# Deeper software pipeline for the raw-Bass attention and batch-norm kernel: re-staged slots, finer loads, six uneven stores, PE warm-up and a shorter final affine

A Trainium2 kernel in raw Bass, reviewed for correctness before it was run.

## The reference

~~~python
import numpy as np
import jax
import jax.numpy as jnp
def _softmax(x, axis=-1):
    return jax.nn.softmax(x, axis=axis)
def _gelu(x):
    return jax.nn.gelu(x, approximate=True)
def _silu(x):
    return jax.nn.silu(x)
def _sigmoid(x):
    return jax.nn.sigmoid(x)
def _layernorm(x, axis=-1, eps=1e-05):
    m = jnp.mean(x, axis=axis, keepdims=True)
    v = jnp.var(x, axis=axis, keepdims=True)
    return (x - m) / jnp.sqrt(v + eps)
def _scatter_add(tgt, idx, src, axis=0):
    return tgt.at[idx].add(src)
def _segment_sum(src, seg, n):
    return jax.ops.segment_sum(src, seg, n)
kernel_name = 'mk_conv_seq_d1_conv_nchw512_r4_563306'
def setup_inputs(seed: int=0):
    np.random.seed(seed)
    _w = jnp.asarray
    def _rec_inputs():
        import jax
        import jax.numpy as jnp
        _gk = jax.random.key(seed)
        x = -0.000125 + 0.9999 * jax.random.normal(jax.random.fold_in(_gk, 1), (16, 128, 16, 16), jnp.float32)
        return x
    x = _rec_inputs()
    def _L0_conv_setup():
        import jax, jax.numpy as jnp
        import numpy as np
        B, C, H, W, HEADS = (16, 128, 16, 16, 8)
        EPS = 1e-05
        key = jax.random.key(seed)
        ks = jax.random.split(key, 5)
        s = C ** (-0.5)
        return {'x': jax.random.normal(ks[0], (B, C, H, W), dtype=jnp.float32), 'Wq': jax.random.normal(ks[1], (C, C), dtype=jnp.float32) * s, 'Wk': jax.random.normal(ks[2], (C, C), dtype=jnp.float32) * s, 'Wv': jax.random.normal(ks[3], (C, C), dtype=jnp.float32) * s, 'Wo': jax.random.normal(ks[4], (C, C), dtype=jnp.float32) * s, 'gamma': jnp.ones((C,), dtype=jnp.float32), 'beta': jnp.zeros((C,), dtype=jnp.float32)}
    _L0_conv_all = _L0_conv_setup()
    _L0_conv_in = {k: v for k, v in _L0_conv_all.items() if k in ('Wq', 'Wk', 'Wv', 'Wo', 'gamma', 'beta')}
    del _L0_conv_all
    return {'x': x, 'L0_conv_Wq': _L0_conv_in['Wq'], 'L0_conv_Wk': _L0_conv_in['Wk'], 'L0_conv_Wv': _L0_conv_in['Wv'], 'L0_conv_Wo': _L0_conv_in['Wo'], 'L0_conv_gamma': _L0_conv_in['gamma'], 'L0_conv_beta': _L0_conv_in['beta']}
def reference(x, L0_conv_Wq, L0_conv_Wk, L0_conv_Wv, L0_conv_Wo, L0_conv_gamma, L0_conv_beta):
    import jax
    import jax.numpy as jnp
    def _L0_conv_ref(x, Wq, Wk, Wv, Wo, gamma, beta):
        import jax, jax.numpy as jnp
        import numpy as np
        B, C, H, W, HEADS = (16, 128, 16, 16, 8)
        EPS = 1e-05
        Bb, Cc, Hh, Ww = x.shape
        d = Cc // HEADS
        n = Hh * Ww
        def proj(Wt):
            return jnp.einsum('oc,bchw->bohw', Wt, x).reshape(Bb, HEADS, d, n)
        q = proj(Wq)
        k = proj(Wk)
        v = proj(Wv)
        k = jax.nn.softmax(k, axis=-2)
        context = jnp.einsum('bhdn,bhen->bhde', k, v)
        out = jnp.einsum('bhdn,bhde->bhen', q, context)
        out = out.reshape(Bb, Cc, Hh, Ww)
        out = jnp.einsum('oc,bchw->bohw', Wo, out)
        y = out + x
        mean = jnp.mean(y, axis=(0, 2, 3), keepdims=True)
        var = jnp.var(y, axis=(0, 2, 3), keepdims=True)
        yn = (y - mean) * jax.lax.rsqrt(var + EPS)
        return yn * gamma[None, :, None, None] + beta[None, :, None, None]
    def _gn(v, G=32, eps=1e-05):
        B_, C_, H_, W_ = v.shape
        g = v.reshape(B_, G, C_ // G, H_, W_)
        m = jnp.mean(g, axis=(2, 3, 4), keepdims=True)
        s = jnp.var(g, axis=(2, 3, 4), keepdims=True)
        return ((g - m) / jnp.sqrt(s + eps)).reshape(v.shape)
    def _ln_c(v, eps=1e-06):
        m = jnp.mean(v, axis=1, keepdims=True)
        s = jnp.var(v, axis=1, keepdims=True)
        return (v - m) / jnp.sqrt(s + eps)
    def _ln_t(v, eps=1e-05):
        m = jnp.mean(v, axis=-1, keepdims=True)
        s = jnp.var(v, axis=-1, keepdims=True)
        return (v - m) / jnp.sqrt(s + eps)
    def _to_tokens(v):
        B_, C_, H_, W_ = v.shape
        return v.reshape(B_, C_, H_ * W_).transpose(0, 2, 1)
    def _from_tokens(t, like):
        B_, C_, H_, W_ = like.shape
        return t.transpose(0, 2, 1).reshape(B_, C_, H_, W_)
    x = _L0_conv_ref(x, L0_conv_Wq, L0_conv_Wk, L0_conv_Wv, L0_conv_Wo, L0_conv_gamma, L0_conv_beta)
    return x
_drawn_inputs = setup_inputs
def setup_inputs(seed=0):
    import zlib
    import numpy as np
    out = dict(_drawn_inputs(seed))
    spreads = {'L0_conv_gamma': (1.0, 0.2), 'L0_conv_beta': (0.0, 0.1)}
    factors = {}
    for name, (base, spread) in spreads.items():
        noise = np.random.default_rng([zlib.crc32(name.encode()), seed]).standard_normal(out[name].shape)
        drawn = base * np.exp(spread * noise) if base else spread * noise
        out[name] = jnp.asarray(drawn.astype(out[name].dtype))
    for name, factor in factors.items():
        out[name] = (out[name] * factor).astype(out[name].dtype)
    return out
~~~

## The kernel before

This version passed the check below.

~~~python
from contextlib import ExitStack
import concourse.bass as bass
from concourse import mybir
ALU = mybir.AluOpType
ACT = mybir.ActivationFunctionType
AX = mybir.AxisListType
F32 = mybir.dt.float32
F32R = mybir.dt.float32r
BF16 = mybir.dt.bfloat16
B = 16
C = 128
N = 256
HEADS = 8
D = C // HEADS
CH = N // 128
PAIRS = B // 2
PN = 2 * N
EPS = 1e-5
def attention_batchnorm(nc: bass.Bass, x, w, affine, out):
    with ExitStack() as ctx:
        def sb(name, shape, dt=F32):
            return ctx.enter_context(nc.sbuf_tensor(name, shape, dt))
        def ps(name, shape, dt=F32):
            return ctx.enter_context(nc.psum_tensor(name, shape, dt))
        def sem(name):
            return ctx.enter_context(nc.semaphore(name))
        w_sb = sb("w_sb", [C, 4 * C])
        wkv = w_sb[:, 0:2 * C]
        wq = w_sb[:, 2 * C:3 * C]
        woT = w_sb[:, 3 * C:4 * C]
        wkv_hi = sb("wkv_hi", [C, 2 * C], F32R)
        wkv_lo = sb("wkv_lo", [C, 2 * C], F32R)
        head_mask = sb("head_mask", [C, C])
        identity = sb("identity", [C, 2, C], BF16)
        gamma_beta = sb("gamma_beta", [C, 2])
        x_sb = sb("x_sb", [C, PAIRS, PN])
        y_sb = sb("y_sb", [C, PAIRS, PN])
        x_hi = sb("x_hi", [C, PAIRS, PN], F32R)
        x_lo = sb("x_lo", [C, PAIRS, PN], F32R)
        k_max = sb("k_max", [128, PAIRS, 2 * CH * HEADS])
        probs = sb("probs", [128, PAIRS, 2 * CH, C])
        k_sum = sb("k_sum", [128, PAIRS, 2 * CH * HEADS])
        k_inv = sb("k_inv", [128, PAIRS, 2 * CH * HEADS])
        v_sb = sb("v_sb", [128, PAIRS, 2 * CH, C])
        ct_sb = sb("ct_sb", [C, PAIRS, 2, C])
        u_sb = sb("u_sb", [C, PAIRS, 2 * C])
        a_hi = sb("a_hi", [C, PAIRS, 2 * C], F32R)
        a_lo = sb("a_lo", [C, PAIRS, 2 * C], F32R)
        stats = sb("stats", [C, PAIRS * 6])
        mean_var = sb("mean_var", [C, 2])
        var_eps = sb("var_eps", [C, 1])
        std = sb("std", [C, 1])
        rstd = sb("rstd", [C, 1])
        scale = sb("scale", [C, 1])
        mean_scale = sb("mean_scale", [C, 1])
        shift = sb("shift", [C, 1])
        kv_ps = ps("kv_ps", [128, 2, 2 * CH, 2 * C])
        ct_ps = ps("ct_ps", [C, 512])
        u_ps = ps("u_ps", [C, 512])
        a_ps = ps("a_ps", [C, 512])
        y_ps = ps("y_ps", [C, PN])
        w_landed = sem("w_landed")
        affine_landed = sem("affine_landed")
        x_landed = [sem(f"x_landed{i}") for i in range(4)]
        mask_zeroed = sem("mask_zeroed")
        consts_ready = sem("consts_ready")
        w_hi_ready = sem("w_hi_ready")
        w_lo_ready = sem("w_lo_ready")
        x_hi_ready = sem("x_hi_ready")
        x_lo_ready = sem("x_lo_ready")
        kv_ready = sem("kv_ready")
        max_ready = sem("max_ready")
        shift_ready = sem("shift_ready")
        exp_ready = sem("exp_ready")
        sum_ready = sem("sum_ready")
        inv_ready = sem("inv_ready")
        probs_ready = sem("probs_ready")
        v_ready = sem("v_ready")
        ct_ready = sem("ct_ready")
        ct_masked = sem("ct_masked")
        u_ready = sem("u_ready")
        u_copied = sem("u_copied")
        a_ready = sem("a_ready")
        a_hi_ready = sem("a_hi_ready")
        a_lo_ready = sem("a_lo_ready")
        y_ready = sem("y_ready")
        y_copied = sem("y_copied")
        y_counted = sem("y_counted")
        final_step = sem("final_step")
        std_ready = sem("std_ready")
        affine_ready = sem("affine_ready")
        out_by_vector = sem("out_by_vector")
        out_by_scalar = sem("out_by_scalar")
        stored = sem("stored")
        PIECES = [(0, 1), (1, 2), (2, 4), (4, 8)]
        x_view = x_sb[:, :, :].rearrange("c p (b n) -> c (p b) n", n=N)
        y_view = y_sb[:, :, :].rearrange("c p (b n) -> c (p b) n", n=N)
        LAST_OF_VECTOR = {0: 1, 1: 2, 3: 3, 4: 4, 6: 5}
        LAST_OF_SCALAR = {2: 1, 5: 2, 7: 3}
        def run_slots(*stages):
            for t in range(-1, PAIRS + 5):
                for stage, lag in stages:
                    if 0 <= t - lag < PAIRS:
                        stage(t - lag)
        block = ctx.enter_context(nc.Block())
        @block.sync
        def _(sp):
            sp.dma_start(x_view[:, 0:2, :], x[0:2].rearrange("b c n -> c b n")).then_inc(x_landed[0], 16)
            sp.dma_start(w_sb[:, :], w).then_inc(w_landed, 16)
            for i, (lo, hi) in enumerate(PIECES[1:], 1):
                sp.dma_start(x_view[:, 2 * lo:2 * hi, :],
                             x[2 * lo:2 * hi].rearrange("b c n -> c b n")).then_inc(x_landed[i], 16)
            sp.dma_start(gamma_beta[:, :], affine).then_inc(affine_landed, 16)
            for p in range(PAIRS):
                if p in LAST_OF_VECTOR:
                    sp.wait_ge(out_by_vector, LAST_OF_VECTOR[p])
                else:
                    sp.wait_ge(out_by_scalar, LAST_OF_SCALAR[p])
                sp.dma_start(out[2 * p:2 * p + 2].rearrange("b c n -> c b n"),
                             y_view[:, 2 * p:2 * p + 2, :]).then_inc(stored, 16)
            sp.wait_ge(stored, 16 * PAIRS)
        @block.gpsimd
        def _(pool):
            nc.gpsimd.memset(head_mask[:, :], 1.0).then_inc(mask_zeroed, 1)
            nc.gpsimd.memset(identity[:, :, :], 0.0).then_inc(mask_zeroed, 1)
            pool.wait_ge(mask_zeroed, 2)
            blocks = head_mask[:, :].rearrange("p (h d) -> p h d", d=D)
            nc.gpsimd.affine_select(out=blocks, in_=blocks, compare_op=ALU.is_ge, fill=0.0, base=0,
                                    pattern=[[-D, HEADS], [0, D]], channel_multiplier=1).then_inc(mask_zeroed, 1)
            pool.wait_ge(mask_zeroed, 3)
            nc.gpsimd.affine_select(out=blocks, in_=blocks, compare_op=ALU.is_ge, fill=0.0, base=D - 1,
                                    pattern=[[D, HEADS], [0, D]], channel_multiplier=-1).then_inc(consts_ready, 1)
            nc.gpsimd.affine_select(out=identity[:, :, :], in_=identity[:, :, :], compare_op=ALU.not_equal,
                                    fill=1.0, base=0, pattern=[[0, 2], [-1, C]],
                                    channel_multiplier=1).then_inc(consts_ready, 1)
            def split_lo(p):
                pool.wait_ge(x_hi_ready, p + 1)
                nc.gpsimd.tensor_tensor(x_lo[:, p, :], x_sb[:, p, :], x_hi[:, p, :].bitcast(F32),
                                        ALU.subtract).then_inc(x_lo_ready, 1)
            def normalise(p):
                pool.wait_ge(inv_ready, p + 1)
                inv = k_inv[:, p, :].rearrange("n (g o) -> n g o", o=1).to_broadcast([128, 2 * CH * HEADS, D])
                heads = probs[:, p].rearrange("n g (h d) -> n (g h) d", d=D)
                nc.gpsimd.tensor_tensor(heads, heads, inv, ALU.mult).then_inc(probs_ready, 1)
            run_slots((normalise, 1), (split_lo, -1))
        @block.scalar
        def _(act):
            def split_hi(p):
                for i, (lo, hi) in enumerate(PIECES):
                    if p == lo:
                        act.wait_ge(x_landed[i], 16)
                nc.scalar.activation(x_hi[:, p, :], x_sb[:, p, :], ACT.Copy).then_inc(x_hi_ready, 1)
            def exponentials(p):
                act.wait_ge(shift_ready, p + 1)
                nc.scalar.activation(probs[:, p], probs[:, p], ACT.Exp).then_inc(exp_ready, 1)
            def copy_values(p):
                nc.scalar.activation(v_sb[:, p], kv_ps[:, p % 2, :, C:2 * C], ACT.Copy).then_inc(v_ready, 1)
            def copy_u(p):
                act.wait_ge(u_ready, p + 1)
                nc.scalar.activation(u_sb[:, p, :], u_ps[:, 0:2 * C], ACT.Copy).then_inc(u_copied, 1)
            def split_a_hi(p):
                act.wait_ge(a_ready, p + 1)
                nc.scalar.activation(a_hi[:, p, :], a_ps[:, 0:2 * C], ACT.Copy).then_inc(a_hi_ready, 1)
            def copy_y(p):
                act.wait_ge(y_ready, p + 1)
                nc.scalar.activation(y_sb[:, p, :], y_ps[:, :], ACT.Copy).then_inc(y_copied, 1)
            run_slots((exponentials, 1), (copy_y, 4), (copy_values, 1), (copy_u, 2), (split_hi, -1), (split_a_hi, 2))
            act.wait_ge(final_step, 2)
            nc.scalar.activation(std[:, :], var_eps[:, :], ACT.Sqrt).then_inc(std_ready, 1)
            act.wait_ge(affine_ready, 1)
            for p in LAST_OF_SCALAR:
                seg = y_sb[:, p, :]
                nc.scalar.activation(seg, seg, ACT.Identity, bias=shift[:, 0:1],
                                     scale=scale[:, 0:1]).then_inc(out_by_scalar, 1)
        @block.vector
        def _(dve):
            dve.wait_ge(w_landed, 16)
            nc.vector.tensor_copy(wkv_hi[:, :], wkv).then_inc(w_hi_ready, 1)
            dve.wait_ge(w_hi_ready, 1)
            nc.vector.tensor_tensor(wkv_lo[:, :], wkv, wkv_hi[:, :].bitcast(F32), ALU.subtract).then_inc(w_lo_ready, 1)
            def shift_keys(p):
                keys = kv_ps[:, p % 2, :, 0:C].rearrange("n g (h d) -> n g h d", d=D)
                dve.wait_ge(kv_ready, p + 1)
                nc.vector.tensor_reduce(k_max[:, p, :], keys, AX.X, ALU.max).then_inc(max_ready, 1)
                dve.wait_ge(max_ready, p + 1)
                largest = k_max[:, p, :].rearrange("n (g h o) -> n g h o", g=2 * CH, o=1)
                nc.vector.tensor_tensor(probs[:, p].rearrange("n g (h d) -> n g h d", d=D), keys,
                                        largest.to_broadcast([128, 2 * CH, HEADS, D]),
                                        ALU.subtract).then_inc(shift_ready, 1)
            def sum_heads(p):
                dve.wait_ge(exp_ready, p + 1)
                nc.vector.tensor_reduce(k_sum[:, p, :], probs[:, p].rearrange("n g (h d) -> n (g h) d", d=D),
                                        AX.X, ALU.add).then_inc(sum_ready, 1)
                dve.wait_ge(sum_ready, p + 1)
                nc.vector.reciprocal(k_inv[:, p, :], k_sum[:, p, :]).then_inc(inv_ready, 1)
            def mask_context(p):
                dve.wait_ge(ct_ready, p + 1)
                if p == 0:
                    dve.wait_ge(consts_ready, 2)
                nc.vector.tensor_tensor(ct_sb[:, p], ct_ps[:, 0:2 * C].rearrange("e (b d) -> e b d", b=2),
                                        head_mask[:, :].rearrange("e (o d) -> e o d", o=1).to_broadcast([C, 2, C]),
                                        ALU.mult).then_inc(ct_masked, 1)
            def split_a_lo(p):
                dve.wait_ge(a_hi_ready, p + 1)
                nc.vector.tensor_tensor(a_lo[:, p, :], a_ps[:, 0:2 * C], a_hi[:, p, :].bitcast(F32),
                                        ALU.subtract).then_inc(a_lo_ready, 1)
            def count_y(p):
                dve.wait_ge(y_copied, p + 1)
                nc.vector.bn_stats(stats[:, p * 6:(p + 1) * 6], y_sb[:, p, :]).then_inc(y_counted, 1)
            run_slots((sum_heads, 1), (mask_context, 2), (count_y, 4), (shift_keys, 0), (split_a_lo, 2))
            dve.wait_ge(y_counted, PAIRS)
            nc.vector.bn_aggr(mean_var[:, :], stats[:, :]).then_inc(final_step, 1)
            dve.wait_ge(final_step, 1)
            nc.vector.tensor_scalar(var_eps[:, :], mean_var[:, 1:2], EPS, None, ALU.add).then_inc(final_step, 1)
            dve.wait_ge(std_ready, 1)
            nc.vector.reciprocal(rstd[:, :], std[:, :]).then_inc(final_step, 1)
            dve.wait_ge(final_step, 3)
            dve.wait_ge(affine_landed, 16)
            nc.vector.tensor_tensor(scale[:, :], rstd[:, :], gamma_beta[:, 0:1], ALU.mult).then_inc(final_step, 1)
            dve.wait_ge(final_step, 4)
            nc.vector.tensor_tensor(mean_scale[:, :], mean_var[:, 0:1], scale[:, :], ALU.mult).then_inc(final_step, 1)
            dve.wait_ge(final_step, 5)
            nc.vector.tensor_tensor(shift[:, :], gamma_beta[:, 1:2], mean_scale[:, :],
                                    ALU.subtract).then_inc(affine_ready, 1)
            dve.wait_ge(affine_ready, 1)
            dve.wait_ge(y_copied, PAIRS)
            for p in LAST_OF_VECTOR:
                seg = y_sb[:, p, :]
                nc.vector.tensor_scalar(seg, seg, scale[:, 0:1], shift[:, 0:1], ALU.mult,
                                        ALU.add).then_inc(out_by_vector, 1)
        @block.tensor
        def _(pe):
            def project(p, image):
                if image == 0:
                    pe.wait_ge(x_hi_ready, p + 1)
                    if p >= 2:
                        pe.wait_ge(v_ready, p - 1)
                    if p == 0:
                        pe.wait_ge(w_lo_ready, 1)
                    pe.wait_ge(x_lo_ready, p + 1)
                for g in range(CH * image, CH * image + CH):
                    px = slice(g * 128, (g + 1) * 128)
                    kv = kv_ps[:, p % 2, g, :]
                    nc.tensor.matmul(kv, x_hi[:, p, px], wkv_hi[:, :], start=True, stop=False)
                    nc.tensor.matmul(kv, x_hi[:, p, px], wkv_lo[:, :], start=False, stop=False)
                    last = nc.tensor.matmul(kv, x_lo[:, p, px], wkv_hi[:, :], start=False, stop=True)
                if image == 1:
                    last.then_inc(kv_ready, 1)
            def context(p):
                pe.wait_ge(probs_ready, p + 1)
                pe.wait_ge(v_ready, p + 1)
                if p >= 1:
                    pe.wait_ge(ct_masked, p)
                for image in range(2):
                    for g in range(CH):
                        last = nc.tensor.matmul(ct_ps[:, image * C:(image + 1) * C], v_sb[:, p, image * CH + g, :],
                                                probs[:, p, image * CH + g, :], start=(g == 0), stop=(g == CH - 1))
                last.then_inc(ct_ready, 1)
            def times_wo(p):
                pe.wait_ge(ct_masked, p + 1)
                if p >= 1:
                    pe.wait_ge(u_copied, p)
                for image in range(2):
                    last = nc.tensor.matmul(u_ps[:, image * C:(image + 1) * C], ct_sb[:, p, image, :], woT,
                                            start=True, stop=True)
                last.then_inc(u_ready, 1)
            def times_wq(p):
                if p >= 1:
                    pe.wait_ge(a_lo_ready, p)
                if p == 0:
                    pe.wait_ge(consts_ready, 2)
                nc.tensor.matmul(a_ps[:, 0:2 * C], identity[:, 0, :], identity[:, :, :].rearrange("c b o -> c (b o)"),
                                 start=True, stop=False)
                pe.wait_ge(u_copied, p + 1)
                nc.tensor.matmul(a_ps[:, 0:2 * C], wq, u_sb[:, p, :], start=False, stop=True).then_inc(a_ready, 1)
            def apply(p):
                pe.wait_ge(a_hi_ready, p + 1)
                if p >= 1:
                    pe.wait_ge(y_copied, p)
                pe.wait_ge(a_lo_ready, p + 1)
                for image in range(2):
                    y = y_ps[:, image * N:(image + 1) * N]
                    cols, px = slice(image * C, (image + 1) * C), slice(image * N, (image + 1) * N)
                    nc.tensor.matmul(y, a_hi[:, p, cols], x_hi[:, p, px], start=True, stop=False)
                    nc.tensor.matmul(y, a_hi[:, p, cols], x_lo[:, p, px], start=False, stop=False)
                    last = nc.tensor.matmul(y, a_lo[:, p, cols], x_hi[:, p, px], start=False, stop=True)
                last.then_inc(y_ready, 1)
            run_slots((context, 2), (lambda p: project(p, 0), 0), (times_wo, 2), (lambda p: project(p, 1), 0),
                      (times_wq, 2), (apply, 3))
def kernel(x, L0_conv_Wq, L0_conv_Wk, L0_conv_Wv, L0_conv_Wo, L0_conv_gamma, L0_conv_beta):
    import numpy as np
    import concourse.bacc as bacc
    from concourse.bass_utils import run_bass_kernel_spmd
    x = np.asarray(x)
    shape = x.shape
    arrays = {
        "x_dram": np.ascontiguousarray(x).reshape(B, C, N),
        "w_dram": np.concatenate([np.asarray(L0_conv_Wk).T, np.asarray(L0_conv_Wv).T,
                                  np.asarray(L0_conv_Wq), np.asarray(L0_conv_Wo).T], axis=1),
        "affine_dram": np.stack([np.asarray(L0_conv_gamma), np.asarray(L0_conv_beta)], axis=1),
    }
    nc = bacc.Bacc("TRN2", target_bir_lowering=False, num_devices=1)
    args = [nc.dram_tensor(n, a.shape, mybir.dt.from_np(a.dtype), kind="ExternalInput").ap()
            for n, a in arrays.items()]
    args.append(nc.dram_tensor("out_dram", (B, C, N), F32, kind="ExternalOutput").ap())
    attention_batchnorm(nc, *args)
    result = run_bass_kernel_spmd(nc, [arrays], core_ids=[0])
    return result.results[0]["out_dram"].reshape(shape)
~~~

## The change

The rewrite shortens start-up, steady state and tail. Weights and the first images arrive in smaller DMAs, zero matmuls warm the PE during the loads, and the high and low splits of x run two pairs ahead. The context, Wq and apply stages move to lags 3, 4 and 5, so that each engine mostly waits on work from an earlier slot. The last pair is counted and normalised straight from PSUM, epsilon becomes the Sqrt bias, shift becomes one fused instruction, and the output leaves in six stores of uneven size.

~~~diff
--- before.py
+++ after.py
@@ -45,30 +45,34 @@
         ct_sb = sb("ct_sb", [C, PAIRS, 2, C])
         u_sb = sb("u_sb", [C, PAIRS, 2 * C])
         a_hi = sb("a_hi", [C, PAIRS, 2 * C], F32R)
         a_lo = sb("a_lo", [C, PAIRS, 2 * C], F32R)
+        warm = sb("warm", [C, 512], BF16)
         stats = sb("stats", [C, PAIRS * 6])
         mean_var = sb("mean_var", [C, 2])
-        var_eps = sb("var_eps", [C, 1])
+        eps = sb("eps", [C, 1])
         std = sb("std", [C, 1])
         rstd = sb("rstd", [C, 1])
         scale = sb("scale", [C, 1])
-        mean_scale = sb("mean_scale", [C, 1])
         shift = sb("shift", [C, 1])
         kv_ps = ps("kv_ps", [128, 2, 2 * CH, 2 * C])
         ct_ps = ps("ct_ps", [C, 512])
         u_ps = ps("u_ps", [C, 512])
         a_ps = ps("a_ps", [C, 512])
         y_ps = ps("y_ps", [C, PN])
-        w_landed = sem("w_landed")
+        wkv_landed = sem("wkv_landed")
+        wqo_landed = sem("wqo_landed")
+        warm_set = sem("warm_set")
+        eps_set = sem("eps_set")
         affine_landed = sem("affine_landed")
-        x_landed = [sem(f"x_landed{i}") for i in range(4)]
+        x_landed = [sem(f"x_landed{i}") for i in range(5)]
         mask_zeroed = sem("mask_zeroed")
         consts_ready = sem("consts_ready")
         w_hi_ready = sem("w_hi_ready")
         w_lo_ready = sem("w_lo_ready")
         x_hi_ready = sem("x_hi_ready")
         x_lo_ready = sem("x_lo_ready")
+        first_lo_ready = sem("first_lo_ready")
         kv_ready = sem("kv_ready")
         max_ready = sem("max_ready")
         shift_ready = sem("shift_ready")
         exp_ready = sem("exp_ready")
@@ -85,41 +89,48 @@
         a_lo_ready = sem("a_lo_ready")
         y_ready = sem("y_ready")
         y_copied = sem("y_copied")
         y_counted = sem("y_counted")
-        final_step = sem("final_step")
+        aggregated = sem("aggregated")
+        rstd_ready = sem("rstd_ready")
+        scale_ready = sem("scale_ready")
+        shift_final = sem("shift_final")
         std_ready = sem("std_ready")
-        affine_ready = sem("affine_ready")
         out_by_vector = sem("out_by_vector")
         out_by_scalar = sem("out_by_scalar")
         stored = sem("stored")
-        PIECES = [(0, 1), (1, 2), (2, 4), (4, 8)]
+        PIECES = [(0, 1), (1, 2), (2, 4), (4, 8), (8, 16)]
         x_view = x_sb[:, :, :].rearrange("c p (b n) -> c (p b) n", n=N)
         y_view = y_sb[:, :, :].rearrange("c p (b n) -> c (p b) n", n=N)
-        LAST_OF_VECTOR = {0: 1, 1: 2, 3: 3, 4: 4, 6: 5}
-        LAST_OF_SCALAR = {2: 1, 5: 2, 7: 3}
+        y_all = y_sb[:, :, :].rearrange("c p n -> c (p n)")
+        BY_VECTOR = [(0, N), (N, PN), (PN, 2 * PN), (3 * PN, 4 * PN), (4 * PN, 5 * PN), (5 * PN, 6 * PN)]
+        BY_SCALAR = [2, 7, 6]
+        STORES = [(0, 1, 1, 0), (1, 4, 3, 0), (4, 6, 0, 1), (6, 8, 4, 0), (8, 12, 6, 0), (12, 16, 0, 3)]
+        LAG_C, LAG_A, LAG_Y = 3, 4, 5
+        WARM_UP = 10
+        AHEAD = 2
+        POOL_AHEAD = 2
         def run_slots(*stages):
-            for t in range(-1, PAIRS + 5):
+            for t in range(-2, PAIRS + 6):
                 for stage, lag in stages:
                     if 0 <= t - lag < PAIRS:
                         stage(t - lag)
         block = ctx.enter_context(nc.Block())
         @block.sync
         def _(sp):
-            sp.dma_start(x_view[:, 0:2, :], x[0:2].rearrange("b c n -> c b n")).then_inc(x_landed[0], 16)
-            sp.dma_start(w_sb[:, :], w).then_inc(w_landed, 16)
-            for i, (lo, hi) in enumerate(PIECES[1:], 1):
-                sp.dma_start(x_view[:, 2 * lo:2 * hi, :],
-                             x[2 * lo:2 * hi].rearrange("b c n -> c b n")).then_inc(x_landed[i], 16)
+            sp.dma_start(w_sb[:, 0:2 * C], w[:, 0:2 * C]).then_inc(wkv_landed, 16)
+            for i, (lo, hi) in enumerate(PIECES):
+                sp.dma_start(x_view[:, lo:hi, :], x[lo:hi].rearrange("b c n -> c b n")).then_inc(x_landed[i], 16)
+                if i == 2:
+                    sp.dma_start(w_sb[:, 2 * C:4 * C], w[:, 2 * C:4 * C]).then_inc(wqo_landed, 16)
             sp.dma_start(gamma_beta[:, :], affine).then_inc(affine_landed, 16)
-            for p in range(PAIRS):
-                if p in LAST_OF_VECTOR:
-                    sp.wait_ge(out_by_vector, LAST_OF_VECTOR[p])
-                else:
-                    sp.wait_ge(out_by_scalar, LAST_OF_SCALAR[p])
-                sp.dma_start(out[2 * p:2 * p + 2].rearrange("b c n -> c b n"),
-                             y_view[:, 2 * p:2 * p + 2, :]).then_inc(stored, 16)
-            sp.wait_ge(stored, 16 * PAIRS)
+            for lo, hi, vector_steps, scalar_steps in STORES:
+                if vector_steps:
+                    sp.wait_ge(out_by_vector, vector_steps)
+                if scalar_steps:
+                    sp.wait_ge(out_by_scalar, scalar_steps)
+                sp.dma_start(out[lo:hi].rearrange("b c n -> c b n"), y_view[:, lo:hi, :]).then_inc(stored, 16)
+            sp.wait_ge(stored, 16 * len(STORES))
         @block.gpsimd
         def _(pool):
             nc.gpsimd.memset(head_mask[:, :], 1.0).then_inc(mask_zeroed, 1)
             nc.gpsimd.memset(identity[:, :, :], 0.0).then_inc(mask_zeroed, 1)
@@ -133,24 +144,32 @@
             nc.gpsimd.affine_select(out=identity[:, :, :], in_=identity[:, :, :], compare_op=ALU.not_equal,
                                     fill=1.0, base=0, pattern=[[0, 2], [-1, C]],
                                     channel_multiplier=1).then_inc(consts_ready, 1)
             def split_lo(p):
-                pool.wait_ge(x_hi_ready, p + 1)
+                pool.wait_ge(x_hi_ready, 2 * p + 2)
                 nc.gpsimd.tensor_tensor(x_lo[:, p, :], x_sb[:, p, :], x_hi[:, p, :].bitcast(F32),
                                         ALU.subtract).then_inc(x_lo_ready, 1)
             def normalise(p):
                 pool.wait_ge(inv_ready, p + 1)
                 inv = k_inv[:, p, :].rearrange("n (g o) -> n g o", o=1).to_broadcast([128, 2 * CH * HEADS, D])
                 heads = probs[:, p].rearrange("n g (h d) -> n (g h) d", d=D)
                 nc.gpsimd.tensor_tensor(heads, heads, inv, ALU.mult).then_inc(probs_ready, 1)
-            run_slots((normalise, 1), (split_lo, -1))
+            for p in range(1, POOL_AHEAD):
+                split_lo(p)
+            run_slots((normalise, 0), (lambda p: split_lo(p) if p >= POOL_AHEAD else None, -AHEAD))
         @block.scalar
         def _(act):
             def split_hi(p):
                 for i, (lo, hi) in enumerate(PIECES):
-                    if p == lo:
+                    if lo == 2 * p:
                         act.wait_ge(x_landed[i], 16)
-                nc.scalar.activation(x_hi[:, p, :], x_sb[:, p, :], ACT.Copy).then_inc(x_hi_ready, 1)
+                nc.scalar.activation(x_hi[:, p, :], x_sb[:, p, :], ACT.Copy).then_inc(x_hi_ready, 2)
+            for image in range(2):
+                act.wait_ge(x_landed[image], 16)
+                px = slice(image * N, (image + 1) * N)
+                nc.scalar.activation(x_hi[:, 0, px], x_sb[:, 0, px], ACT.Copy).then_inc(x_hi_ready, 1)
+            for p in range(1, AHEAD):
+                split_hi(p)
             def exponentials(p):
                 act.wait_ge(shift_ready, p + 1)
                 nc.scalar.activation(probs[:, p], probs[:, p], ACT.Exp).then_inc(exp_ready, 1)
             def copy_values(p):
@@ -163,35 +182,48 @@
                 nc.scalar.activation(a_hi[:, p, :], a_ps[:, 0:2 * C], ACT.Copy).then_inc(a_hi_ready, 1)
             def copy_y(p):
                 act.wait_ge(y_ready, p + 1)
                 nc.scalar.activation(y_sb[:, p, :], y_ps[:, :], ACT.Copy).then_inc(y_copied, 1)
-            run_slots((exponentials, 1), (copy_y, 4), (copy_values, 1), (copy_u, 2), (split_hi, -1), (split_a_hi, 2))
-            act.wait_ge(final_step, 2)
-            nc.scalar.activation(std[:, :], var_eps[:, :], ACT.Sqrt).then_inc(std_ready, 1)
-            act.wait_ge(affine_ready, 1)
-            for p in LAST_OF_SCALAR:
-                seg = y_sb[:, p, :]
-                nc.scalar.activation(seg, seg, ACT.Identity, bias=shift[:, 0:1],
-                                     scale=scale[:, 0:1]).then_inc(out_by_scalar, 1)
+            def copy_y_but_last(p):
+                if p < PAIRS - 1:
+                    copy_y(p)
+            run_slots((split_a_hi, LAG_A), (copy_u, LAG_C), (exponentials, 0), (copy_y_but_last, LAG_Y), (copy_values, 0),
+                      (lambda p: split_hi(p) if p >= AHEAD else None, -AHEAD))
+            act.wait_ge(aggregated, 1)
+            nc.scalar.activation(std[:, :], mean_var[:, 1:2], ACT.Sqrt, bias=eps[:, 0:1]).then_inc(std_ready, 1)
+            act.wait_ge(shift_final, 1)
+            for p in BY_SCALAR:
+                nc.scalar.activation(y_sb[:, p, :], y_sb[:, p, :] if p < PAIRS - 1 else y_ps[:, :], ACT.Identity,
+                                     bias=shift[:, 0:1], scale=scale[:, 0:1]).then_inc(out_by_scalar, 1)
         @block.vector
         def _(dve):
-            dve.wait_ge(w_landed, 16)
+            nc.vector.memset(warm[:, :], 0.0).then_inc(warm_set, 1)
+            nc.vector.memset(eps[:, :], EPS).then_inc(eps_set, 1)
+            dve.wait_ge(wkv_landed, 16)
             nc.vector.tensor_copy(wkv_hi[:, :], wkv).then_inc(w_hi_ready, 1)
             dve.wait_ge(w_hi_ready, 1)
             nc.vector.tensor_tensor(wkv_lo[:, :], wkv, wkv_hi[:, :].bitcast(F32), ALU.subtract).then_inc(w_lo_ready, 1)
+            for image in range(2):
+                dve.wait_ge(x_hi_ready, image + 1)
+                px = slice(image * N, (image + 1) * N)
+                nc.vector.tensor_tensor(x_lo[:, 0, px], x_sb[:, 0, px], x_hi[:, 0, px].bitcast(F32),
+                                        ALU.subtract).then_inc(first_lo_ready, 1)
+            def keys(p):
+                return kv_ps[:, p % 2, :, 0:C].rearrange("n g (h d) -> n g h d", d=D)
+            def largest_keys(p):
+                dve.wait_ge(kv_ready, p + 1)
+                nc.vector.tensor_reduce(k_max[:, p, :], keys(p), AX.X, ALU.max).then_inc(max_ready, 1)
             def shift_keys(p):
-                keys = kv_ps[:, p % 2, :, 0:C].rearrange("n g (h d) -> n g h d", d=D)
-                dve.wait_ge(kv_ready, p + 1)
-                nc.vector.tensor_reduce(k_max[:, p, :], keys, AX.X, ALU.max).then_inc(max_ready, 1)
                 dve.wait_ge(max_ready, p + 1)
                 largest = k_max[:, p, :].rearrange("n (g h o) -> n g h o", g=2 * CH, o=1)
-                nc.vector.tensor_tensor(probs[:, p].rearrange("n g (h d) -> n g h d", d=D), keys,
+                nc.vector.tensor_tensor(probs[:, p].rearrange("n g (h d) -> n g h d", d=D), keys(p),
                                         largest.to_broadcast([128, 2 * CH, HEADS, D]),
                                         ALU.subtract).then_inc(shift_ready, 1)
             def sum_heads(p):
                 dve.wait_ge(exp_ready, p + 1)
                 nc.vector.tensor_reduce(k_sum[:, p, :], probs[:, p].rearrange("n g (h d) -> n (g h) d", d=D),
                                         AX.X, ALU.add).then_inc(sum_ready, 1)
+            def invert_sums(p):
                 dve.wait_ge(sum_ready, p + 1)
                 nc.vector.reciprocal(k_inv[:, p, :], k_sum[:, p, :]).then_inc(inv_ready, 1)
             def mask_context(p):
                 dve.wait_ge(ct_ready, p + 1)
@@ -204,41 +236,46 @@
                 dve.wait_ge(a_hi_ready, p + 1)
                 nc.vector.tensor_tensor(a_lo[:, p, :], a_ps[:, 0:2 * C], a_hi[:, p, :].bitcast(F32),
                                         ALU.subtract).then_inc(a_lo_ready, 1)
             def count_y(p):
-                dve.wait_ge(y_copied, p + 1)
-                nc.vector.bn_stats(stats[:, p * 6:(p + 1) * 6], y_sb[:, p, :]).then_inc(y_counted, 1)
-            run_slots((sum_heads, 1), (mask_context, 2), (count_y, 4), (shift_keys, 0), (split_a_lo, 2))
+                if p < PAIRS - 1:
+                    dve.wait_ge(y_copied, p + 1)
+                else:
+                    dve.wait_ge(y_ready, p + 1)
+                nc.vector.bn_stats(stats[:, p * 6:(p + 1) * 6], y_sb[:, p, :] if p < PAIRS - 1 else y_ps[:, :]
+                                   ).then_inc(y_counted, 1)
+            run_slots((largest_keys, 0), (mask_context, LAG_C), (shift_keys, 0), (split_a_lo, LAG_A), (count_y, LAG_Y + 1),
+                      (sum_heads, 0), (invert_sums, 0))
             dve.wait_ge(y_counted, PAIRS)
-            nc.vector.bn_aggr(mean_var[:, :], stats[:, :]).then_inc(final_step, 1)
-            dve.wait_ge(final_step, 1)
-            nc.vector.tensor_scalar(var_eps[:, :], mean_var[:, 1:2], EPS, None, ALU.add).then_inc(final_step, 1)
+            nc.vector.bn_aggr(mean_var[:, :], stats[:, :]).then_inc(aggregated, 1)
             dve.wait_ge(std_ready, 1)
-            nc.vector.reciprocal(rstd[:, :], std[:, :]).then_inc(final_step, 1)
-            dve.wait_ge(final_step, 3)
+            nc.vector.reciprocal(rstd[:, :], std[:, :]).then_inc(rstd_ready, 1)
+            dve.wait_ge(rstd_ready, 1)
             dve.wait_ge(affine_landed, 16)
-            nc.vector.tensor_tensor(scale[:, :], rstd[:, :], gamma_beta[:, 0:1], ALU.mult).then_inc(final_step, 1)
-            dve.wait_ge(final_step, 4)
-            nc.vector.tensor_tensor(mean_scale[:, :], mean_var[:, 0:1], scale[:, :], ALU.mult).then_inc(final_step, 1)
-            dve.wait_ge(final_step, 5)
-            nc.vector.tensor_tensor(shift[:, :], gamma_beta[:, 1:2], mean_scale[:, :],
-                                    ALU.subtract).then_inc(affine_ready, 1)
-            dve.wait_ge(affine_ready, 1)
-            dve.wait_ge(y_copied, PAIRS)
-            for p in LAST_OF_VECTOR:
-                seg = y_sb[:, p, :]
+            nc.vector.tensor_tensor(scale[:, :], rstd[:, :], gamma_beta[:, 0:1], ALU.mult).then_inc(scale_ready, 1)
+            dve.wait_ge(scale_ready, 1)
+            nc.vector.scalar_tensor_tensor(out=shift[:, :], in0=mean_var[:, 0:1], scalar=scale[:, 0:1],
+                                           in1=gamma_beta[:, 1:2], op0=ALU.mult, op1=ALU.subtract,
+                                           reverse1=True).then_inc(shift_final, 1)
+            dve.wait_ge(shift_final, 1)
+            dve.wait_ge(y_copied, PAIRS - 1)
+            for lo, hi in BY_VECTOR:
+                seg = y_all[:, lo:hi]
                 nc.vector.tensor_scalar(seg, seg, scale[:, 0:1], shift[:, 0:1], ALU.mult,
                                         ALU.add).then_inc(out_by_vector, 1)
         @block.tensor
         def _(pe):
             def project(p, image):
+                pe.wait_ge(x_hi_ready, 2 * p + image + 1)
                 if image == 0:
-                    pe.wait_ge(x_hi_ready, p + 1)
                     if p >= 2:
                         pe.wait_ge(v_ready, p - 1)
                     if p == 0:
                         pe.wait_ge(w_lo_ready, 1)
-                    pe.wait_ge(x_lo_ready, p + 1)
+                if p == 0:
+                    pe.wait_ge(first_lo_ready, image + 1)
+                elif image == 0:
+                    pe.wait_ge(x_lo_ready, p)
                 for g in range(CH * image, CH * image + CH):
                     px = slice(g * 128, (g + 1) * 128)
                     kv = kv_ps[:, p % 2, g, :]
                     nc.tensor.matmul(kv, x_hi[:, p, px], wkv_hi[:, :], start=True, stop=False)
@@ -256,8 +293,10 @@
                         last = nc.tensor.matmul(ct_ps[:, image * C:(image + 1) * C], v_sb[:, p, image * CH + g, :],
                                                 probs[:, p, image * CH + g, :], start=(g == 0), stop=(g == CH - 1))
                 last.then_inc(ct_ready, 1)
             def times_wo(p):
+                if p == 0:
+                    pe.wait_ge(wqo_landed, 16)
                 pe.wait_ge(ct_masked, p + 1)
                 if p >= 1:
                     pe.wait_ge(u_copied, p)
                 for image in range(2):
@@ -284,10 +323,13 @@
                     nc.tensor.matmul(y, a_hi[:, p, cols], x_hi[:, p, px], start=True, stop=False)
                     nc.tensor.matmul(y, a_hi[:, p, cols], x_lo[:, p, px], start=False, stop=False)
                     last = nc.tensor.matmul(y, a_lo[:, p, cols], x_hi[:, p, px], start=False, stop=True)
                 last.then_inc(y_ready, 1)
-            run_slots((context, 2), (lambda p: project(p, 0), 0), (times_wo, 2), (lambda p: project(p, 1), 0),
-                      (times_wq, 2), (apply, 3))
+            pe.wait_ge(warm_set, 1)
+            for _ in range(WARM_UP):
+                nc.tensor.matmul(y_ps[:, :], warm[:, 0:C], warm[:, :], start=True, stop=True)
+            run_slots((lambda p: project(p, 0), 0), (lambda p: project(p, 1), 0), (context, LAG_C), (times_wq, LAG_A),
+                      (times_wo, LAG_C), (apply, LAG_Y))
 def kernel(x, L0_conv_Wq, L0_conv_Wk, L0_conv_Wv, L0_conv_Wo, L0_conv_gamma, L0_conv_beta):
     import numpy as np
     import concourse.bacc as bacc
     from concourse.bass_utils import run_bass_kernel_spmd
~~~

## The check

The check is the build for the chip, then a run in the instruction-level simulator with its race detector on. The run must end, and the outputs must be finite and agree with the reference within bounds. The ways it can end:

A. it passes
B. a data race: two accesses to the same memory (SBUF, PSUM or DRAM) that nothing orders, a PSUM bank conflict among them
C. a semaphore race: a wait that different increments can meet, or an increment or clear that is not ordered with a wait and can change what the wait sees
D. deadlock or hang: instructions wait on each other for ever, whether the build finds the cycle, the simulator stops, or the run times out
E. NaN or inf turns up in an output or on the way
F. wrong values: finite, but they differ from the reference by more than the check allows
G. a read of memory that was never written or still holds another tile's data, or an access out of bounds
H. the build refuses the kernel: no space, an operand or instruction that the hardware rules do not allow, or a check of the builder such as low-precision accumulation
I. the chip stops the program with an error

## The review, before the run

**Slot order (deadlock).** In slot t the queues run as follows.
- PE: project(t), context(t-3), times_wq(t-4), times_wo(t-3), apply(t-5).
- DVE: largest_keys(t), mask_context(t-3), shift_keys(t), split_a_lo(t-4), count_y(t-6), sum_heads(t), invert_sums(t).
- ACT: split_a_hi(t-4), copy_u(t-3), exponentials(t), copy_y(t-5), copy_values(t), split_hi(t+2).
- Pool: normalise(t), split_lo(t+2).

Inside a slot, times_wo needs mask_context, which needs only project and context, both earlier on PE. split_a_lo needs split_a_hi, which needs times_wq, ahead of times_wo. apply needs only slot t-1 results. There is no cycle. `range(-2, PAIRS + 6)` reaches t=13, where count_y(7) runs.

**Counts.**
- `x_hi_ready` goes 1, 2, 4, …, 16. PE waits `2 * p + image + 1` and Pool waits `2 * p + 2`; both are right, and only ACT increments.
- `x_lo_ready` starts with pair 1, so `pe.wait_ge(x_lo_ready, p)` is exact. Pair 0 uses `first_lo_ready` 1 and 2.
- `y_copied` ends at 7. apply(7) waits 7, the DVE tail waits `PAIRS - 1`, and count_y(7) uses `y_ready` 8.
- Loads: `lo == 2 * p` selects pieces 2, 3 and 4 for pairs 1, 2 and 4; the prologue takes pieces 0 and 1.
- Stores: vector steps are image 0, image 1, then pairs 1, 3, 4, 5. Scalar steps are pairs 2, 7, 6. Thresholds 1, 3, 4, 6 and 1, 3 match every range in `STORES`.

**PSUM.** kv_ps takes four banks and the other four tensors one each, eight in all.
- project(p) waits `v_ready` p-1, so copy_values(p-2) is done. ACT waited on `shift_ready` before that copy, so DVE's key reads are done too and never overlap ACT in that bank.
- a_ps: DVE reads after `a_hi_ready`, and PE rewrites after `a_lo_ready`.
- y_ps: the warm-up and apply are both PE. For pair 7, bn_stats precedes `aggregated`, and ACT reads y_ps again only after `shift_final`.

**SBUF.** Per-pair buffers are not recycled. wq and woT are covered by `wqo_landed` at times_wo(0) in slot 3, before times_wq(0) in slot 4. In-place normalisation follows the `y_counted` wait, directly on DVE or through `shift_final` on ACT. The tail waits on rstd, scale and shift, and mean_var reaches DVE's later read through `std_ready`. About 140 KiB per partition is used.

**Least trust: `eps`.** `nc.vector.memset(eps[:, :], EPS).then_inc(eps_set, 1)` has no waiter. ACT's Sqrt reads eps after `act.wait_ge(aggregated, 1)`, whose increment belongs to a much later DVE instruction. The Trainium skill's TensorE page calls the ACT and DVE queues strict FIFO, and its PSUM page says engine-attached updates fire at completion. The later DVE increment therefore covers the memset. The passing version already relies on such cover on PE, where `last.then_inc(ct_ready, 1)` speaks for earlier matmuls. A detector that gave DVE no in-order completion would report a race here.

**Second: `then_inc(x_hi_ready, 2)`.** The Trainium skill's overview says compute semaphores step by 1. A builder enforcing that would refuse the kernel. The counting itself is sound: a wait for 2p+1 is met only by the jump from 2p to 2p+2.

**Third: `reverse1=True`** in scalar_tensor_tensor. It must exist and swap the second operation, giving beta − mean·scale. Without the swap the shift would have the wrong sign.

**Numerics.** Sqrt(var + eps) with eps as bias is the same value as before. bn_stats over 512 fp32 values in PSUM sees the data a copy would have held. Warm-up writes zeros that apply(0) overwrites with `start=True`.

Chances: A 74%, B 8%, C 2%, D 2%, E 1%, F 3%, G 1%, H 8%, I 1%.
Forecast: A.

## The result

The version passed the check.

## An earlier try

An earlier version of this change failed with a semaphore race:

~~~text
SemaphoreRace: Pool (I-85) increments semaphore 115:x_lo_ready from 2 to 4 and is not ordered after PE (I-364)'s wait for it >= 1, which can be met by DVE (I-215) (incremented it to 1) and also by this update: on hardware the wait may pass after either.
~~~

From that version to this one:

~~~diff
--- before.py
+++ after.py
@@ -71,6 +71,7 @@
         w_lo_ready = sem("w_lo_ready")
         x_hi_ready = sem("x_hi_ready")
         x_lo_ready = sem("x_lo_ready")
+        first_lo_ready = sem("first_lo_ready")
         kv_ready = sem("kv_ready")
         max_ready = sem("max_ready")
         shift_ready = sem("shift_ready")
@@ -146,7 +147,7 @@
             def split_lo(p):
                 pool.wait_ge(x_hi_ready, 2 * p + 2)
                 nc.gpsimd.tensor_tensor(x_lo[:, p, :], x_sb[:, p, :], x_hi[:, p, :].bitcast(F32),
-                                        ALU.subtract).then_inc(x_lo_ready, 2)
+                                        ALU.subtract).then_inc(x_lo_ready, 1)
             def normalise(p):
                 pool.wait_ge(inv_ready, p + 1)
                 inv = k_inv[:, p, :].rearrange("n (g o) -> n g o", o=1).to_broadcast([128, 2 * CH * HEADS, D])
@@ -205,7 +206,7 @@
                 dve.wait_ge(x_hi_ready, image + 1)
                 px = slice(image * N, (image + 1) * N)
                 nc.vector.tensor_tensor(x_lo[:, 0, px], x_sb[:, 0, px], x_hi[:, 0, px].bitcast(F32),
-                                        ALU.subtract).then_inc(x_lo_ready, 1)
+                                        ALU.subtract).then_inc(first_lo_ready, 1)
             def keys(p):
                 return kv_ps[:, p % 2, :, 0:C].rearrange("n g (h d) -> n g h d", d=D)
             def largest_keys(p):
@@ -270,7 +271,10 @@
                         pe.wait_ge(v_ready, p - 1)
                     if p == 0:
                         pe.wait_ge(w_lo_ready, 1)
-                pe.wait_ge(x_lo_ready, 2 * p + image + 1)
+                if p == 0:
+                    pe.wait_ge(first_lo_ready, image + 1)
+                elif image == 0:
+                    pe.wait_ge(x_lo_ready, p)
                 for g in range(CH * image, CH * image + CH):
                     px = slice(g * 128, (g + 1) * 128)
                     kv = kv_ps[:, p % 2, g, :]
~~~

## Why

**Two low-part semaphores, one engine each.** The earlier try decides this place. There DVE raised `x_lo_ready` by 1 for each image of pair 0, and Pool raised the same semaphore by 2 per later pair. PE waited on `2 * p + image + 1`, which is 1 for pair 0, image 0.

Pool's first update is `split_lo(1)`, the reported step from 2 to 4. It waited only on `x_hi_ready`, which ACT raises, so nothing put it after DVE's two subtractions or after PE's wait. Had it landed first, the count would have met PE's waits for 1 and 2 with pair 0's `x_lo` unwritten.

The printed diff changes only this. DVE now raises `first_lo_ready`, and pair 0 waits `pe.wait_ge(first_lo_ready, image + 1)`. Pool alone raises `x_lo_ready`, by 1, and later pairs wait `pe.wait_ge(x_lo_ready, p)`. Pool makes seven increments and the last wait is for 7.

**`x_hi_ready` in unequal steps.** ACT alone raises it: 1, 2, then by 2 up to 16. PE's wait for 2p+1, with p of at least 1, is met only by the jump from 2p to 2p+2. The pass shows that the build and the detector accept a compute increment of 2. The earlier try, which also used one, reached the race detector.

**`eps`.** `eps_set` has no waiter. ACT reads `eps` after `act.wait_ge(aggregated, 1)`, raised by a later instruction of the engine that wrote it. The pass shows that the detector takes this as ordered. With the memset on Pool and no wait, the order would have to come through Pool's later increments, such as `probs_ready`, and the chain from them to ACT (not run).

**The last pair in PSUM.** ACT copies seven pairs, so `y_copied` ends at 7. `count_y(7)` waits on `y_ready` instead, and the tail waits `dve.wait_ge(y_copied, PAIRS - 1)`. A leftover wait for 8 would never be met (not run). DVE's read of `y_ps` comes before `aggregated`, and ACT reads that bank again only after `act.wait_ge(shift_final, 1)`, so the two readers do not meet there.

**Slot order.** In a slot PE issues `times_wq` at lag 4 before `times_wo` at lag 3. ACT issues `split_a_hi` before `copy_u` in the same order, and DVE masks the context before it splits `a_lo`. Every wait between these stages is met by work of an earlier slot, or by work of the same slot that does not depend on the waiting stage. `project(p)` reuses its two kv banks after `v_ready` reaches p-1. ACT's copy behind that count follows ACT's wait on `shift_ready` in `exponentials`, so DVE's reads of the keys are finished too.

**Stores.** The vector steps finish image 0, image 1, then pairs 1, 3, 4 and 5; the scalar steps finish pairs 2, 7 and 6. The last store covers pairs 6 and 7 and waits for scalar step 3. A threshold of 2 there would let pair 6 leave before its affine (not run).

**The shift.** The matching values settle that `reverse1=True` gives beta minus mean times scale.

**Not settled.** One pass does not show by which rule the detector accepts `eps`. It shows nothing about whether the deeper pipeline is faster, and nothing about the detector's verdict on the slips marked not run.

## On a chip

No run on a chip is shown. By the Trainium skill's ScalarE page, Sqrt on the chip is a table approximation with a loose error budget, so the final scale should be compared with the reference there. What the ten warm-up matmuls and the new lags gain is also open, since the result shown gives no timing.

## The review in hindsight

The review was right. Its deciding step was to close the eps doubt with "The later DVE increment therefore covers the memset" instead of taking the unwaited `eps_set` for a fault. The exact end counts helped as well: "`y_copied` ends at 7" with each of its waiters. The step of 2 on `x_hi_ready` and `reverse1` were raised as build or sign risks, and the pass closed both for this check.

One real gap stands. For the low parts it wrote "`x_lo_ready` starts with pair 1, so `pe.wait_ge(x_lo_ready, p)` is exact" and stopped at the arithmetic. In the earlier try every wait also fitted the intended running total, and it still failed. The property that matters is that DVE alone raises `first_lo_ready` and Pool alone raises `x_lo_ready`. The review stated this for `x_hi_ready` ("only ACT increments") and left it unsaid at the one place where the pair 0 work moves to a different engine. A semaphore race at 2% was therefore a correct call with its strongest reason missing.

## What to carry to other kernels

When part of a stage moves to another engine, list which engines raise each semaphore of that stage as well as the totals. If two unordered engines raise one count, a low wait can be met by the wrong one, as the earlier try showed; a semaphore per producer cured it. When a last trip skips a copy, recount the end value of its semaphore and check every waiter, including those in the tail.
